# A change to a kernel

A Trainium2 kernel in raw Bass. Each change is traced through the code before it is run; then its result is given, and at the end why.

## The inputs

From the reference program:

~~~python
kernel_name = 'mk_xattn_ffn_d4_seqx_r8_10d64e'
~~~

The reference program's inputs, by name, type and shape:

~~~text
x: float32 [4, 256, 256]
ctx_1024: float32 [4, 256, 128]
fside_BxSx2_0: float32 [4, 256, 2]
L0_xattn_in_proj_w: float32 [256, 128]
L0_xattn_conv_w: float32 [256, 1, 4]
L0_xattn_conv_b: float32 [256]
L0_xattn_x_proj_w: float32 [40, 256]
L0_xattn_dt_proj_w: float32 [256, 8]
L0_xattn_dt_proj_b: float32 [256]
L0_xattn_A_log: float32 [256, 16]
L0_xattn_D: float32 [256]
L0_ffn_gate_w: float32 [8, 256]
L0_ffn_w1: float32 [8, 128, 256]
L0_ffn_w2: float32 [8, 256, 128]
L0_ffn_w3: float32 [8, 128, 256]
L0_ffn_sw1: float32 [128, 256]
L0_ffn_sw2: float32 [256, 128]
L0_ffn_sw3: float32 [128, 256]
L1_xattn_Wq: float32 [256, 256]
L1_xattn_Wkv: float32 [128, 512]
L1_xattn_Wout: float32 [256, 256]
L1_xattn_bout: float32 [256]
L1_ffn_w_fc: float32 [1024, 256]
L1_ffn_w_proj: float32 [256, 1024]
L2_xattn_Wq: float32 [128, 128]
L2_xattn_bq: float32 [128]
L2_xattn_Wk: float32 [128, 128]
L2_xattn_bk: float32 [128]
L2_ffn_norm1_w: float32 [256]
L2_ffn_norm2_w: float32 [256]
L2_ffn_wq: float32 [256, 2048]
L2_ffn_wk: float32 [256, 512]
L2_ffn_wv: float32 [256, 512]
L2_ffn_wo: float32 [2048, 256]
L2_ffn_gate_w: float32 [256, 8]
L2_ffn_w1: float32 [8, 256, 512]
L2_ffn_w3: float32 [8, 256, 512]
L2_ffn_w2: float32 [8, 512, 256]
L3_xattn_Wq: float32 [256, 2048]
L3_xattn_Wk: float32 [128, 2048]
L3_xattn_Wv: float32 [128, 2048]
L3_xattn_Wo: float32 [2048, 256]
L3_xattn_gq: float32 [128]
L3_xattn_gk: float32 [128]
L3_ffn_gate_w: float32 [64, 256]
L3_ffn_mask_up_w: float32 [8, 256, 8]
L3_ffn_gate_proj_w: float32 [8, 176, 256]
L3_ffn_up_proj_w: float32 [8, 176, 256]
L3_ffn_down_proj_w: float32 [8, 256, 176]
L3_ffn_inv_map: int32 [8, 8]
~~~

## The kernel

This version passes the check below. Parts that the changes do not touch are left out, as marked.

~~~python
from contextlib import ExitStack
import concourse.bass as bass
import numpy as np
from concourse import mybir
ALU = mybir.AluOpType
ACT = mybir.ActivationFunctionType
AX = mybir.AxisListType
F32 = mybir.dt.float32
BF16 = mybir.dt.bfloat16
I32 = mybir.dt.int32
U32 = mybir.dt.uint32
P = 128
B, S, D, C = 4, 256, 256, 128
TOK = B * S
NT = TOK // P
KD = D // P
HALF = 512
# ... lines 18 to 20 left out
class Steps:
    def __init__(self, eng, sem):
        self.eng, self.sem, self.base, self.n = eng, sem, 0, 0
    def __call__(self, ins):
        ins.then_inc(self.sem, 1)
        self.n += 1
        self.eng.wait_ge(self.sem, self.base + self.n)
    def enter(self, turn, per_turn):
        self.outer, self.per_turn = self.base + self.n, per_turn
        self.base, self.n = turn * per_turn + self.outer, 0
    def leave(self, turns):
        assert self.n == self.per_turn, (self.n, self.per_turn)
        self.base, self.n = self.outer + turns * self.per_turn, 0
# ... lines 34 to 54 left out
class Room:
    def __init__(self, tensor, size):
        self.tensor, self.size, self.at = tensor, size, 0
    def take(self, *shape, dt=F32, rows=P):
        n = int(np.prod(shape))
        words = n if dt in (F32, I32, U32) else (n + 1) // 2
        a = self.tensor[0:rows, self.at:self.at + words]
        self.at += words
        assert self.at <= self.size, (self.at, self.size)
        if dt != F32:
            a = a.bitcast(dt)
        names = " ".join(f"d{i}" for i in range(len(shape)))
# ... lines 67 to 80 stand in the diff
    step(pool.tensor_tensor(out, v, minus_half, ALU.pow))
    step(pool.tensor_tensor(h, v, minus_half, ALU.mult))
    for _ in range(1):
        step(pool.tensor_tensor(t1, out, out, ALU.mult))
        step(pool.tensor_tensor(t1, t1, h, ALU.mult))
        step(pool.tensor_tensor(t1, t1, three_halves, ALU.add))
# ... lines 87 to 95 left out
def setup(g):
    s = g.sem
    def sync(sp):
        x_t = g.d["x"].rearrange("(i p) d -> p i d", p=P)
        for h in range(2):
            sp.dma_start(g.X[:, 4 * h:4 * h + 4, :], x_t[:, 4 * h:4 * h + 4, :]).then_inc(s["x_in"], 16)
        sp.dma_start(g.CT, g.d["ctxT"]).then_inc(s["ctx_in"], 16)
    def tensor(pe):
        pe.wait_ge(s["ident"], 3)
    def gpsimd(pool):
        pool.memset(g.ident, 0.0).then_inc(s["ident"], 1)
        pool.wait_ge(s["ident"], 1)
        pool.affine_select(out=g.ident, in_=g.ident, compare_op=ALU.not_equal, fill=1.0, base=0,
                           pattern=[[-1, P]], channel_multiplier=1).then_inc(s["ident"], 1)
        pool.wait_ge(s["ident"], 2)
        pool.tensor_copy(g.identb, g.ident).then_inc(s["ident"], 1)
# ... lines 112 to 115 left out
    return dict(sync=sync, gpsimd=gpsimd, tensor=tensor)
def after_layer(g):
    count = g.done_count
    def wait(eng):
        if count:
            eng.wait_ge(g.sem["layer_done"], count)
    return {name: wait for name in ENGINES}
def recycle(g):
    s = g.sem
    def gpsimd(pool):
# ... lines 126 to 136 stand in the diff
            dve.wait_ge(s["x_in"], 32)
        for i in range(NT):
            ins = dve.bn_stats(out=g.stats[:, i, :], in_=src[:, i, :])
        step(ins)
# ... lines 141 to 179 stand in the diff
    NS, E2, DR, TAPS = 16, 2, 8, 4
    ra = g.roomA
    ra.at = 0
    g.roomB.at = 0
    rb = g.roomB
# ... lines 185 to 200 left out
    A = ra.take(E2 * NS)
# ... lines 202 to 209 left out
    def sync(sp):
        for a, name in ((w_in, "m_in"), (small, "m_small"), (w_xp, "m_xp"), (w_dt, "m_dt")):
            sp.dma_start(a, d[name]).then_inc(s["m_weights"], 16)
# ... lines 213 to 292 left out
        act.activation(y_flat, x_flat, ACT.Tanh, scale=0.5).then_inc(s["m_thz"], 1)
# ... lines 294 to 298 left out
        act.activation(e, e, ACT.Exp, scale=-1.0).then_inc(s["m_e"], 1)
# ... lines 300 to 313 left out
    def vector(dve):
        step = g.dve_steps
# ... lines 316 to 390 left out
        for b in range(4):
            dve.wait_ge(s["m_back"], b + 1)
            xs = g.X[:, 2 * b:2 * b + 2, :].rearrange("p i d -> p (i d)")
            dve.tensor_tensor(xs, xs, g.bank(b), ALU.add).then_inc(s["layer_done"], 1)
    def gpsimd(pool):
        pool.memset(zeros, 0.0).then_inc(s["m_zeros"], 1)
        pool.wait_ge(s["m_zeros"], 1)
        for r in range(3):
            pool.tensor_copy(sel[32 * r:32 * r + 32], g.ident[32 * r:32 * r + 32, 32 * r:32 * r + 32]
                             .unsqueeze(2).to_broadcast([2 * NS, 2 * NS, P])).then_inc(s["m_sel"], 1)
            pool.wait_ge(s["m_sel"], r + 1)
        with pool.Fori(0, NS) as n:
            pool.wait_ge(s["m_scanned"], n * 2 + 4)
            pool.wait_ge(s["m_c_copied"], n + 1)
# ... lines 405 to 411 stand in the diff
    E = 8
    soft = scores == "softmax"
    def tensor_logits(pe):
        pe.wait_ge(s["xt_ready"], r.xt_done)
# ... lines 416 to 432 left out
    def scalar(act):
        logits = g.ps[:, 3 * HALF:3 * HALF + NT * E]
        if not soft:
            act.wait_ge(s[pre + "logits"], 1)
            act.activation(r.a, logits, ACT.Exp, scale=-1.0).then_inc(s[pre + "exp"], 1)
        else:
            act.wait_ge(s[pre + "shift"], 1)
            act.activation(r.b, r.b, ACT.Exp).then_inc(s[pre + "exp"], 1)
        for k in range(2 * E):
            act.wait_ge(s[pre + "cb_psum"], k + 1)
            act.copy(r.cb[:, k // 2, (k % 2) * HALF:(k % 2 + 1) * HALF], g.bank(k % 2)).then_inc(s[pre + "cb"], 1)
    def vector(dve):
        step = g.dve_steps
        logits = g.ps[:, 3 * HALF:3 * HALF + NT * E]
        t3 = lambda a: a.rearrange("p (t e) -> p t e", e=E)
        pair = [P, NT, E, E]
# ... lines 449 to 486 left out
    room = g.roomA
    room.at = 0
# ... lines 489 to 491 left out
    wroom.at = g.weights_at
# ... lines 493 to 495 left out
    g.weights_at = wroom.at
    def sync(sp):
        sp.dma_start(w_gate, d["f0_gate"]).then_inc(s["f0_weights"], 16)
        for kt in range(KD):
            sp.dma_start(w_up[:, kt], d["f0_up"][:, kt]).then_inc(s["f0_weights"], 16)
        sp.dma_start(w_down, d["f0_down"]).then_inc(s["f0_weights"], 16)
# ... lines 502 to 526 left out
    def scalar(act):
        for half in range(2):
            for e in range(E):
                q = (half * E + e) % 2
                act.wait_ge(s["f0_gc"], half * E + e + 1)
                act.activation(th[:, q], gc[:, q], ACT.Tanh, scale=0.5).then_inc(s["f0_th"], 1)
    def vector(dve):
        step = g.dve_steps
# ... lines 535 to 554 left out
            dve.tensor_tensor(x4, x4, sums, ALU.add).then_inc(s["layer_done"], 1)
# ... lines 556 to 561 left out
    base = g.done_count
    g.done_count += 2
    head = norm(g)
    r.xt_done = g.xt_done
    ranked = router(g, s, "f0_", w_gate, r, "sigmoid", early=lambda pe: up(pe, 0, 0))
    return [dict(sync=sync, vector=credits)] + head + [dict(tensor=weights_in)] + ranked + [
        dict(tensor=tensor, scalar=scalar, vector=vector)]
def attn1(g):
    s, d = g.sem, g.d
    H, HD, SLOT, PARTS, ROWS = 32, 8, 64, 6, 51
    HP = H // 2
    Q_SLOTS, K_SLOTS = (4, 2, 5), (5, 1, 4)
    room = g.roomA
    room.at = 0
    aug = [room.take(NT, H, SLOT, dt=BF16) for _ in range(2)]
    spent = Room(g.roomB.tensor, 8000)
    tr = [room.take(HP, S, dt=BF16), spent.take(HP, S, dt=BF16)]
    trD = [room.take(HP, S, dt=BF16), spent.take(HP, S, dt=BF16)]
    V = room.take(NT, H, HD + 1)
# ... lines 581 to 584 left out
    w.at = g.weights_at
    w_q, w_kv, w_out = w.take(KD, D), w.take(2 * D), w.take(KD, D)
    bias = w.take(D)
    pos = w.take(NT, 2)
    g.weights_at = w.at
# ... lines 590 to 592 left out
    t1, t2 = w.take(H, HD), w.take(H, HD)
# ... lines 594 to 602 left out
    def sync(sp):
        for a, name in ((w_q, "a1_q"), (w_kv, "a1_kv"), (w_out, "a1_out"), (pos, "a1_pos")):
            sp.dma_start(a, d[name]).then_inc(s["a1_weights"], 16)
        sp.dma_start(bias, d["a1_bias"].partition_broadcast(P)).then_inc(s["a1_weights"], 16)
        sp.dma_start(raw8[:, 0:KD * 4 * D], d["f1_fc"].rearrange("p k n -> p (k n)")).then_inc(s["f1_weights"], 16)
        sp.dma_start(raw8[:, KD * 4 * D:], d["f1_proj"].rearrange("p f n -> p (f n)")).then_inc(s["f1_weights"], 16)
    def tensor(pe):
# ... lines 610 to 662 left out
            def weigh(hp):
                if hp == 0:
                    pe.wait_ge(s["a1_o_read"], t + 1)
                    pe.wait_ge(s["a1_vb"], t + 1)
                pe.wait_ge(s["a1_exp"], t * HP + hp + 1)
                for m in range(2):
                    h = 2 * hp + m
                    for kt in range(2):
                        ins = pe.matmul(g.ps[32 * (h % 4):32 * (h % 4) + HD + 1, 4 * HALF + (h // 4) * S:4 * HALF + (h // 4 + 1) * S],
                                        Vb[:, kt, h, :], PT[:, hp % 2, m, kt, :], start=(kt == 0), stop=(kt == 1))
                ins.then_inc(s["a1_pv"], 1)
# ... lines 674 to 712 left out
        for bank in range(4):
            kt, t0 = bank // 2, 4 * (bank % 2)
# ... lines 715 to 724 left out
    def scalar(act):
# ... lines 726 to 728 left out
        for u in range(2 * NT + 1):
# ... lines 730 to 737 left out
            if u:
# ... lines 739 to 742 left out
                act.copy(a[:, :, second:second + HD], res[:, (u - 1) % 2]).then_inc(s["a1_p2"], 1)
                first = (Q_SLOTS, K_SLOTS)[which][0] * HD
                src = a[:, :, first:first + HD].unsqueeze(2).to_broadcast([P, H, 2, HD])
                if which:
                    dst = a[:, :, 0:4 * HD].rearrange("p h (a b c) -> p h a b c", a=2, b=2)[:, :, :, 0, :]
                else:
                    dst = a[:, :, 0:2 * HD].rearrange("p h (a c) -> p h a c", a=2)
                act.copy(dst, src).then_inc(s["a1_dup1"], 1)
        act.sem_inc(s["a1_tr"], 2)
        act.wait_ge(s["a1_proj_read"], 2 * NT)
        def turn(t, D, A):
            def copies(k):
                which, r = (1, 0, 0)[k // 4], k % 4
                act.wait_ge(s["a1_tr_psum"], (t + 1) * 12 + k + 1)
                dst = (trD if k >= 8 else tr)[which][:, 8 * (r % 2):8 * (r % 2) + 8, (r // 2) * P:(r // 2 + 1) * P]
                act.copy(dst, g.bank(k % 2).bitcast(BF16).rearrange("p (h t) -> p h t", t=P)).then_inc(s["a1_tr"], 1)
            if D:
                act.wait_ge(s["a1_pv"], t * HP + 2)
                act.copy(Vb, V[:, tile_of(t, 0, 2), :, :]).then_inc(s["a1_vb"], 1)
            if D and A:
                act.wait_ge(s["a1_kd"], t + 1)
            for hp in range(HP):
# ... lines 765 to 767 left out
                if D:
                    act.wait_ge(s["a1_tsc"], t * HP + hp + 1)
                    act.wait_ge(s["a1_pv"], t * HP + hp + 1)
                    act.activation(PT[:, hp % 2].rearrange("p m k q -> p (m k q)"), g.ps[:, 2 * HALF:4 * HALF], ACT.Exp,
                                   scale=float(HD) ** -0.5).then_inc(s["a1_exp"], 1)
            if D:
                act.wait_ge(s["a1_pv"], t * HP + HP + 2)
                act.copy(ot.rearrange("p g q -> p (g q)"), g.ps[:, 4 * HALF:8 * HALF]).then_inc(s["a1_ot"], 1)
# ... lines 776 to 779 left out
        with act.Fori(0, B - 1) as b:
            turn(b, True, True)
        turn(B - 1, True, False)
        for bank in range(4):
            act.wait_ge(s["a1_at_psum"], bank + 1)
# ... lines 785 to 792 stand in the diff
            pool.wait_ge(s["a1_aug"], u + 1)
            pool.tensor_copy(a[:, :, 3 * HD:4 * HD], a[:, :, c:c + HD]).then_inc(s["a1_dup2"], 1)
        pool.wait_ge(s["f1_wmax"], 1)
        pool.partition_all_reduce(f1.allmax[:, 1:3], f1.amax[:, 1:3], P, bass.bass_isa.ReduceOp.max).then_inc(s["f1_allmax"], 1)
    def vector(dve):
        step = g.dve_steps
# ... lines 799 to 818 left out
        dve.wait_ge(s["a1_ones"], 3)
# ... lines 820 to 853 left out
        def turn(t, D, A):
            if D:
                part = bass.ds(t * TOK, TOK) if not isinstance(t, int) else slice(t * TOK, (t + 1) * TOK)
                inv = f1.inv_w[:, bass.ds(t, 1)] if not isinstance(t, int) else f1.inv_w[:, t:t + 1]
                step(quantise(dve, step, w8[:, part], raw8[:, part], inv, tmp[:, 0:TOK], tmp[:, TOK:]))
            if A:
                for hp in range(HP):
                    dve.wait_ge(s["a1_nat"], (t + 1) * HP + hp + 1)
                    scores = g.ps[:, 0:2 * HALF].rearrange("p (m q k) -> p m q k", m=2, k=S)
                    dve.tensor_reduce(maxneg[:, :, 2 * hp:2 * hp + 2].rearrange("p q m -> p m q"), scores, AX.X, ALU.max,
                                      negate=True).then_inc(s["a1_max_read"], 1)
# ... lines 865 to 901 left out
        for k in range(4):
            xs = g.X[:, 2 * k:2 * k + 2, :]
            dve.wait_ge(s["a1_out"], k + 1)
            step(dve.tensor_tensor(xs, xs, g.bank(4 + k).rearrange("p (i d) -> p i d", d=D), ALU.add))
            dve.tensor_tensor(xs, xs, bias.unsqueeze(1).to_broadcast([P, 2, D]), ALU.add).then_inc(s["layer_done"], 1)
    head = norm(g)
    xt_done = g.xt_done
# ... lines 909 to 922 stand in the diff
    h8 = room.take(F, TOK, dt=BF16)
# ... lines 924 to 930 stand in the diff
        pool.wait_ge(s["f1_hm"], 1)
        pool.partition_all_reduce(allmax[:, 3:4], hm, P, bass.bass_isa.ReduceOp.max).then_inc(s["f1_allmax"], 1)
    def tensor(pe):
        for half in range(2):
            pe.wait_ge(s["f1_x8"], half + 1)
            for kt in range(KD):
                for t in range(4):
                    ins = pe.transpose(g.bank(2 * half + kt).bitcast(BF16)[:, t * P:(t + 1) * P],
# ... lines 939 to 944 stand in the diff
                pe.wait_ge(s["f1_relu"], f + 1)
                for half in range(2):
                    for kt in range(KD):
# ... lines 948 to 953 stand in the diff
                pe.wait_ge(s["f1_zeroed"], 1)
                for bank in range(4):
                    pe.matmul(g.bank(bank), g.identb, zeros, start=True, stop=True)
            for i in range(NT):
                ins = pe.matmul(g.ps[:, i * D:(i + 1) * D], h8[:, f, i * P:(i + 1) * P], w8_pr[:, f, :],
# ... lines 959 to 964 stand in the diff
                act.wait_ge(s["f1_x8t_psum"], 2 * half + kt + 1)
                act.copy(x8T[:, kt, half * HALF:(half + 1) * HALF], g.bank(2 * half + kt).bitcast(BF16)[:, 0:HALF])\
                   .then_inc(s["f1_x8t"], 1)
        act.wait_ge(s["f1_prod"], 1)
        act.sem_inc(s["f1_relu"], 2)
        with act.Fori(0, F // 2) as it:
            for q in range(2):
                f = it * 2 + q
                act.wait_ge(s["f1_h_psum"], f + 1)
                act.activation(hT[:, bass.ds(f, 1), :].rearrange("p f t -> p (f t)"),
                               g.ps[:, (4 + 2 * q) * HALF:(6 + 2 * q) * HALF], ACT.Relu, scale=prod[:, 0:1]).then_inc(s["f1_relu"], 1)
        act.wait_ge(s["f1_prod"], 2)
        for f in range(F):
            if f >= 4:
                act.wait_ge(s["f1_h8"], f - 3)
# ... lines 980 to 985 stand in the diff
        dve.wait_ge(s["f1_allmax"], 2)
        step(dve.tensor_scalar(scale[:, 0:1], allmax[:, 0:1], 1 / FP8_MAX, 1e-6, ALU.mult, ALU.max))
        step(dve.reciprocal(inv[:, 0:1], scale[:, 0:1]))
# ... lines 989 to 994 left out
        dve.tensor_tensor(prod[:, 0:1], scale[:, 0:1], scale[:, 1:2], ALU.mult).then_inc(s["f1_prod"], 1)
        for f in range(F):
            dve.wait_ge(s["f1_relu"], f + 3)
            ins = dve.tensor_reduce(hmax[:, f:f + 1], hT[:, f, :], AX.X, ALU.max)
        step(ins)
        dve.tensor_reduce(hm, hmax, AX.X, ALU.max).then_inc(s["f1_hm"], 1)
        dve.wait_ge(s["f1_allmax"], 3)
        step(dve.tensor_tensor(allmax[:, 3:4], allmax[:, 3:4], allmax[:, 3:4], ALU.mult))
        step(dve.tensor_scalar(scale[:, 3:4], allmax[:, 3:4], 1 / FP8_MAX, 1e-6, ALU.mult, ALU.max))
# ... lines 1004 to 1117 stand in the diff
    KV, HQ, HD = 4, 4, P
    SCALE = float(HD) ** -0.5
    NU = HQ * B
    room = g.roomA
    room.at = 0
    g.XR = room.take(NT, D)
    qT, kT, V = room.take(HQ, TOK), room.take(TOK), room.take(NT, P)
    OT = room.take(HQ, TOK)
# ... lines 1126 to 1128 left out
    gain, mask = g.late.take(2), room.take(P, dt=BF16)
    top, total, inv = room.take(3, 2), room.take(3, 2), room.take(3, 2)
    slots = g.late.take(2, ATTN3_WORDS)
    g.attn3_end = room.at
    def parts(q):
        w, at = slots[:, q], 0
# ... lines 1135 to 1139 left out
    def sync(sp):
        for a, name in ((gain, "a3_gain"), (cos, "a3_cos"), (sin, "a3_sin")):
            sp.dma_start(a, d[name]).then_inc(s["a3_small"], 16)
        with sp.Fori(0, KV // 2) as it:
            for q in range(2):
                sp.wait_ge(s["a3_turn"], it * 2 + q + 1)
                sp.dma_start(slots[:, q], d["a3_w"][bass.ds(it * 2 + q, 1), :, :].rearrange("a p n -> (a p) n"))\
                  .then_inc(s[f"a3_w{q}"], 16)
    def gpsimd(pool):
# ... lines 1149 to 1152 left out
        with pool.Fori(0, KV) as kv:
            for r in range(5):
                dst = kT if r == 0 else qT[:, r - 1, :]
                pool.wait_ge(s["a3_turned"], kv * 5 + r + 1)
                pool.tensor_tensor(dst, ra[:, r % 2], rb[:, r % 2], ALU.add).then_inc(s["a3_rope"], 1)
    def tensor(pe):
        pe.wait_ge(s["a3_mask"], 2)
        pe.wait_ge(s["xt_ready"], xt_done)
# ... lines 1161 to 1203 left out
                def weigh(u):
                    b = u % B
                    bank = g.bank(4 + u % 2)
                    if u == 0:
                        pe.wait_ge(s["a3_proj_read"], kv * 6 + 5)
                    pe.wait_ge(s["a3_pt"], kv * NU + u + 1)
                    if u >= 2:
                        pe.wait_ge(s["a3_ot"], kv * NU + u - 1)
                    pe.matmul(bank[:, 0:S], V[:, 2 * b, :], PT[:, u % 2, 0:S], start=True, stop=False)
                    pe.matmul(bank[:, P:S], V[:, 2 * b + 1, :], PT[:, u % 2, S:3 * P], start=False, stop=True)\
                      .then_inc(s["a3_pv"], 1)
# ... lines 1215 to 1232 left out
    def scalar(act):
        with act.Fori(0, KV) as kv:
# ... lines 1235 to 1245 left out
            def exps(u):
# ... lines 1247 to 1249 left out
                for qt, (a, b) in enumerate(((0, P), (P, 3 * P))):
                    ins = act.activation(Pn[:, u % 3, a:b], g.bank(u % 3)[:, a:b], ACT.Exp, scale=SCALE,
                                         bias=top[:, u % 3, qt:qt + 1], accum_out=total[:, u % 3, qt:qt + 1])
# ... lines 1253 to 1263 left out
    def vector(dve):
        step = g.dve_steps
# ... lines 1266 to 1268 left out
        with dve.Fori(0, KV) as kv:
# ... lines 1270 to 1281 left out
            def maxima(u):
# ... lines 1283 to 1286 left out
                dve.tensor_scalar(top[:, u % 3, :], top[:, u % 3, :], SCALE, None, ALU.mult).then_inc(s["a3_top"], 1)
# ... lines 1288 to 1293 left out
            def keep(u):
                h, b = u // B, u % B
                dve.wait_ge(s["a3_pv"], kv * NU + u + 1)
                dve.tensor_copy(OT[:, h, b * S:(b + 1) * S], g.bank(4 + u % 2, S)).then_inc(s["a3_ot"], 1)
# ... lines 1298 to 1308 left out
            for k in range(4):
                dve.wait_ge(s["a3_out"], kv * 4 + k + 1)
                xs = g.XN[:, 2 * k:2 * k + 2, :].rearrange("p i d -> p (i d)")
                ins = dve.tensor_tensor(xs, xs, g.bank(6 + k % 2), ALU.add)
                ins.then_inc(s["a3_added"], 1)
            dve.wait_ge(s["a3_added"], kv * 4 + 5)
            dve.sem_inc(s["a3_turn"], 1)
            step.leave(KV)
    def credits(dve):
# ... lines 1318 to 1324 stand in the diff
    return [loads] + head + [dict(tensor=tensor, scalar=scalar, vector=vector)]
MOE3_WORDS = KD * 8 * P + 4 * D
MOE3_BLOCKS = (2 * TOK + 8 * (P - 1)) // P
def moe3(g):
    s, d = g.sem, g.d
    E, F, NB = 8, 4, MOE3_BLOCKS
    WB = 4
    GROUPS = (0, 1, 3, 8, 15, NB)
    room = g.roomA
    room.at = NT * D
    gain, w_gate = g.late.take(2), g.late.take(KD, E)
# ... lines 1336 to 1346 left out
    over, blocks, base, ends = room.take(E, E), room.take(E), room.take(E), room.take(E)
# ... lines 1348 to 1353 left out
    again.at = rows_at
# ... lines 1355 to 1357 left out
    kept.at = max(g.attn3_end, room.at)
    first, ones = kept.take(P, dt=BF16), kept.take(P, dt=BF16)
    steps_of, none = kept.take(E + NB), kept.take(D)
    xs = g.nc.dram_tensor("m3_rows", [NB * P, D], F32).ap()
# ... lines 1362 to 1365 left out
    def sync(sp):
        sp.dma_start(gain, d["m3_gain"]).then_inc(s["m3_small"], 16)
        sp.dma_start(w_gate, d["m3_gate"]).then_inc(s["m3_small"], 16)
# ... lines 1369 to 1466 left out
    def scalar(act):
# ... lines 1468 to 1470 left out
        def rows_in(b):
# ... lines 1472 to 1474 left out
            for kt in range(KD):
                act.activation(xT[:, b % 2, kt, :], g.bank(b % 2)[:, kt * P:(kt + 1) * P], ACT.Copy,
                               scale=gain[:, kt:kt + 1]).then_inc(s["m3_xt"], 1)
# ... lines 1478 to 1490 left out
    def vector(dve):
        step = g.dve_steps
        pair = [P, NT, E, E]
# ... lines 1494 to 1518 left out
        before = g.ps[:, 2 * HALF:2 * HALF + NT * E].rearrange("p (t e) -> p t e", e=E)
# ... lines 1520 to 1530 left out
        dve.tensor_scalar(table, table_e, float(E - 1), None, ALU.min).then_inc(s["m3_table"], 1)
# ... lines 1532 to 1550 left out
        for i in range(NT):
            dve.wait_ge(s[f"m3_got{i}"], 32)
            step(dve.scalar_tensor_tensor(g.X[:, i, :], got[:, 0, i, :], weight[:, 0, i:i + 1], g.X[:, i, :],
                                          ALU.mult, ALU.add))
            ins = dve.scalar_tensor_tensor(g.X[:, i, :], got[:, 1, i, :], weight[:, 1, i:i + 1], g.X[:, i, :],
                                           ALU.mult, ALU.add)
# ... lines 1557 to 1563 stand in the diff
A4_QKV, A4_O = KD * P + 2 * P, D
def attn4(g):
    s, d = g.sem, g.d
    H, HD = 16, P
    SCALE = float(HD) ** -0.5
    room = g.roomA
    room.at = 0
    norm_k, norm_q = room.take(2, NT, P), room.take(2, NT, P)
    kT, qT, V, OT = (room.take(2, TOK) for _ in range(4))
    sq = room.take(2, NT, P)
    Pn, PT = room.take(3, 2, S), room.take(2, 2, S)
    top, total, inv = room.take(3, 2), room.take(3, 2), room.take(3, 2)
# ... lines 1576 to 1580 left out
    PAIRS = ((0, 1), (6, 7))
# ... lines 1582 to 1587 left out
    def sync(sp):
        sp.dma_start(gains, d["a4_gains"]).then_inc(s["a4_small"], 16)
        def heads(n):
            for q in range(2):
                sp.wait_ge(s["a4_v_psum"], n * 2 + q + 1)
                sp.dma_start(w_qkv[:, q], d["a4_qkv"][bass.ds(n * 2 + q, 1), :, :].rearrange("a p n -> (a p) n"))\
                  .then_inc(s[f"a4_wqkv{q}"], 16)
        def outs(n):
            sp.wait_ge(s["a4_out"], n * 4 + 1)
            sp.dma_start(w_o, d["a4_o"][bass.ds(n, 1), :, :].rearrange("a p n -> (a p) n")
                         .rearrange("p (q n) -> p q n", q=2)).then_inc(s["a4_wo"], 16)
        heads(0)
        with sp.Fori(0, H // 2 - 1) as it:
            heads(it + 1)
            outs(it)
        outs(H // 2 - 1)
# ... lines 1604 to 1676 left out
            def weigh(n):
                q, b = n // B, n % B
                if b == 0:
                    pe.wait_ge(s["a4_v"], t * 2 + q + 1)
                pe.wait_ge(s["a4_pt"], t * 8 + n + 1)
                if n:
                    pe.wait_ge(s["a4_ot"], t * 8 + n)
                for kt in range(2):
                    ins = pe.matmul(g.bank(5, S), V[:, q, (2 * b + kt) * P:(2 * b + kt + 1) * P], PT[:, n % 2, kt, :],
                                    start=(kt == 0), stop=(kt == 1))
                ins.then_inc(s["a4_pv"], 1)
# ... lines 1688 to 1761 left out
        step = Steps(pool, s["a4_pool_steps"])
# ... lines 1763 to 1776 left out
        step = g.dve_steps
# ... lines 1778 to 1826 left out
        dve.sem_inc(s["layer_done"], 1)
# ... lines 1828 to 1834 left out
    head = norm(g)
    xt_done = g.xt_done
# ... lines 1837 to 1841 left out
def ffn5(g):
# ... lines 1843 to 1845 left out
    ROWS = (REST, P)
    room = g.roomA
    room.at = 0
# ... lines 1849 to 1868 left out
    def sync(sp):
        sp.dma_start(w_gate, d["f5_gate"]).then_inc(s["f5_small"], 16)
        sp.dma_start(first_mu, d["f5_mu0"]).then_inc(s["f5_small"], 16)
        sp.dma_start(idx_i, d["f5_inv"].partition_broadcast(E)).then_inc(s["f5_small"], 16)
        with sp.Fori(0, G // 2) as it:
            for q in range(2):
                sp.wait_ge(s["f5_down"], (it * 2 + q + 1) * NU)
                sp.dma_start(slots[:, q], d["f5_w"][bass.ds(it * 2 + q, 1), :, :].rearrange("a p n -> (a p) n"))\
                  .then_inc(s[f"f5_w{q}"], 16)
# ... lines 1878 to 1912 left out
        for kt in range(KD):
# ... lines 1914 to 1951 left out
    def scalar(act):
        act.wait_ge(s["f5_shifted"], 1)
        flat2 = lambda a: a.rearrange("p a b -> p (a b)")
        act.activation(flat2(sc), flat2(sc), ACT.Exp).then_inc(s["f5_exp"], 1)
        act.wait_ge(s["f5_weT_psum"], 1)
        act.copy(weT, g.ps[0:E, 0:TOK]).then_inc(s["f5_weT"], 1)
        def spread(k):
            act.wait_ge(s["f5_cb_psum"], k + 1)
            act.copy(cb[:, k // 2, (k % 2) * HALF:(k % 2 + 1) * HALF], g.bank(6 + k % 2)).then_inc(s["f5_cb"], 1)
        for k in range(4):
            spread(k)
        act.wait_ge(s["f5_shifted"], 2)
        act.activation(flat2(soft), flat2(soft), ACT.Exp).then_inc(s["f5_exp"], 1)
        for k in range(4, 2 * G):
            spread(k)
        act.wait_ge(s["f5_softT_psum"], 1)
        act.copy(softT, g.ps[0:E, 0:TOK]).then_inc(s["f5_softT"], 1)
        with act.Fori(0, G) as n:
            for u in range(NU):
                act.wait_ge(s["f5_up_psum"], n * NU + u + 1)
                act.wait_ge(s["f5_h"], n * NU + u + 1)
                m = ROWS[u % 2]
                act.activation(th[0:m, u % 2], g.bank(4 + 2 * (u % 2), rows=m), ACT.Tanh, scale=0.5).then_inc(s["f5_th"], 1)
    def gpsimd(pool):
        pool.iota(row.bitcast(I32), [[0, 1]], base=0, channel_multiplier=1).then_inc(s["f5_row"], 1)
    def vector(dve):
        step = g.dve_steps
# ... lines 1979 to 2024 left out
        for kt in range(KD):
# ... lines 2026 to 2051 left out
        for k in range(4):
            xs = g.X[:, 2 * k:2 * k + 2, :].rearrange("p i d -> p (i d)")
            dve.tensor_tensor(xs, xs, g.bank(k), ALU.add).then_inc(s["layer_done"], 1)
    def credits(dve):
        dve.sem_inc(s["f5_down"], 2 * NU)
    g.done_count += 4
    head = norm(g)
    xt_done = g.xt_done
    return [dict(sync=sync, vector=credits)] + head + [dict(gpsimd=gpsimd, tensor=tensor, scalar=scalar, vector=vector)]
LAYERS = (mamba, ffn0, attn1, ffn1, attn2, recycle, attn3, moe3, attn4, ffn5,)
# ... lines 2062 to 2068 stand in the diff
        own = sb("own", 2 * NT * D + KD * TOK + TOK + P + P // 2 + 240)
        g.X = own.take(NT, D)
        g.XN = own.take(NT, D)
        g.XT = own.take(KD, TOK)
        g.CT = own.take(TOK)
        g.ident = own.take(P)
        g.identb = own.take(P, dt=BF16)
        g.stats = own.take(NT, 6)
        g.before = own.take(8, 8)
        g.mv = own.take(NT, 2)
        g.f1 = Bundle()
        g.f1.amax, g.f1.allmax, g.f1.scale, g.f1.inv, g.f1.inv_w = (own.take(4) for _ in range(5))
        g.var, g.rstd, g.t8a, g.t8b = (own.take(NT) for _ in range(4))
        g.roomA = sb("roomA", 25600)
        g.roomB = sb("roomB", 18900)
        g.late = Room(g.roomB.tensor, 18900)
        g.late2 = Room(g.roomB.tensor, 18900)
        g.late2.at = 11600
        psum = ctx.enter_context(nc.psum_tensor("psum", [P, 8 * HALF], F32))
        g.ps = psum
        g.bank = lambda b, n=HALF, rows=P: psum[0:rows, b * HALF:b * HALF + n]
        g.dve_steps = Steps(nc.vector, g.sem["dve_steps"])
        g.done_count = 0
        g.weights_at = 1200
# ... lines 2093 to 2095 left out
        def finish_sync(sp):
            sp.wait_ge(g.sem["layer_done"], g.done_count)
            sp.dma_start(out.rearrange("(i p) d -> p i d", p=P), g.X).then_inc(g.sem["out_stored"], 16)
            sp.wait_ge(g.sem["out_stored"], 16)
        parts.append(dict(sync=finish_sync))
        block = ctx.enter_context(nc.Block())
        @block.sync
        def _(sp):
# ... lines 2104 to 2107 left out
        def _(act):
# ... lines 2109 to 2112 left out
        def _(dve):
# ... lines 2114 to 2117 left out
        def _(pool):
# ... lines 2119 to 2122 left out
        def _(pe):
# ... lines 2124 to 2198 left out
~~~

## The check

Each version is built for the chip and then run in the instruction-level simulator with its race detector on. The run must end, and the outputs must be finite and agree with the reference within bounds. A version can fail by a data race, a semaphore race, a deadlock, NaN or inf, wrong values, a read of memory that it has not written, or a refusal by the build. The simulator fills memory that was never written with NaN and refuses most reads of bytes that still belong to an earlier tile. The race detector takes semaphore waits and drains, with what follows from them, as order. Queue order serves between TensorE's matmuls and transposes, except in the row-tile case below; on another engine it does not order a compute instruction's write after an earlier compute instruction's read, whatever the distance. It also counts as data races, when nothing orders them, two engines on one PSUM bank and 32-partition quadrant, reads included; two matmuls from different row tiles of one tiling mode into one bank and quadrant; and two Pool instructions in which different Q7 cores both read or both write the same 16 partitions, the cores being counted from each operand's start partition. A wait on an engine's compute instruction covers its earlier compute instructions. Most reads of SBUF or PSUM bytes last written under another tensor's name are refused, padding included.

## Change 1, to the kernel above

~~~diff
--- before.py
+++ after.py
@@ -67,14 +67,6 @@
         if len(shape) == 1:
             return a
         return a.rearrange(f"p ({names}) -> p {names}", **{f"d{i}": shape[i] for i in range(1, len(shape))})
-def rsqrt_steps(dve, step, out, v, t1, t2, eps, src=None):
-    step(dve.tensor_scalar(v, v if src is None else src, eps, None, ALU.add))
-    step(dve.tensor_scalar(out.bitcast(I32), v.bitcast(I32), -0.5, float(0x5F3759DF), ALU.mult, ALU.add))
-    for _ in range(3):
-        step(dve.tensor_tensor(t1, out, out, ALU.mult))
-        step(dve.scalar_tensor_tensor(t2, t1, -0.5, v, ALU.mult, ALU.mult))
-        step(dve.scalar_tensor_tensor(out, t2, 1.5, out, ALU.add, ALU.mult))
-RSQRT_STEPS = 11
 def rsqrt_steps_pool(pool, step, out, v, t1, h, consts):
     minus_half, three_halves, eps = (consts[:, k] for k in range(3))
     step(pool.tensor_tensor(v, v, eps, ALU.add))
@@ -126,11 +118,28 @@
         pool.sem_clear(s.numbers)
         pool.sem_inc(s["recycled"], 1)
     return [dict(gpsimd=gpsimd)] + [{name: lambda eng: eng.wait_ge(s["recycled"], 1)} for name in ENGINES]
-def norm(g, transposed=True, src=None, dst=None, rms=False, gain=None):
+def rsqrt_two(dve, step, out, v, t1, t2, eps, src):
+    K = 3 / 8
+    step(dve.tensor_scalar(v, src, eps, None, ALU.add))
+    step(dve.tensor_scalar(out.bitcast(I32), v.bitcast(I32), -0.5, float(0x5F3759DF), ALU.mult, ALU.add))
+    step(dve.tensor_tensor(t1, out, out, ALU.mult))
+    step(dve.tensor_tensor(t2, t1, v, ALU.mult))
+    step(dve.scalar_tensor_tensor(t1, t2, -10 / 3, t2, ALU.add, ALU.mult))
+    step(dve.scalar_tensor_tensor(out, t1, 5.0, out, ALU.add, ALU.mult))
+    step(dve.tensor_tensor(t1, out, out, ALU.mult))
+    step(dve.scalar_tensor_tensor(t2, t1, -0.5 * K ** 3, v, ALU.mult, ALU.mult))
+    return dve.scalar_tensor_tensor(out, t2, 1.5 * K, out, ALU.add, ALU.mult)
+def norm(g, transposed=True, src=None, dst=None, rms=False, gain=None, gain_in=None, alone=False):
     s, n = g.sem, g.n_norm
     g.n_norm += 1
     src = g.X if src is None else src
     dst = g.XN if dst is None else dst
+    OWN = NT if alone else 5
+    own0, tail0 = g.n_own, g.n_tail
+    g.n_own += OWN
+    g.n_tail += NT - OWN
+    g_tr = g.n_xt
+    eps = 1e-5
     def vector(dve):
         step = g.dve_steps
         if n == 0:
@@ -141,39 +150,70 @@
         for i in range(NT):
             ins = dve.bn_aggr(out=g.mv[:, i, :], in_=g.stats[:, i, :])
         step(ins)
+        mean, var = g.mv[:, :, 0], g.mv[:, :, 1]
         if rms:
-            step(dve.tensor_tensor(g.t8a, g.mv[:, :, 0], g.mv[:, :, 0], ALU.mult))
-            step(dve.tensor_tensor(g.var, g.mv[:, :, 1], g.t8a, ALU.add))
-        rsqrt_steps(dve, step, g.rstd, g.var, g.t8a, g.t8b, 1e-5, src=None if rms else g.mv[:, :, 1])
-        for i in range(NT):
+            step(dve.tensor_tensor(g.t8a, mean, mean, ALU.mult))
+            step(dve.tensor_tensor(g.var, var, g.t8a, ALU.add))
+        ins = rsqrt_two(dve, step, g.rstd, g.var, g.t8a, g.t8b, eps, g.var if rms else var)
+        if rms or alone:
+            ins.then_inc(s["norm_rstd"], 1)
+            dve.wait_ge(s["norm_rstd"], n + 1)
+        else:
+            step(ins)
+            dve.scalar_tensor_tensor(g.t8b, mean, -1.0, g.rstd, ALU.mult, ALU.mult).then_inc(s["norm_rstd"], 1)
+        for i in range(OWN):
             if rms:
                 ins = dve.tensor_scalar(dst[:, i, :], src[:, i, :], g.rstd[:, i:i + 1], None, ALU.mult)
             else:
-                ins = dve.tensor_scalar(dst[:, i, :], src[:, i, :], g.mv[:, i, 0:1], g.rstd[:, i:i + 1],
+                ins = dve.tensor_scalar(dst[:, i, :], src[:, i, :], mean[:, i:i + 1], g.rstd[:, i:i + 1],
                                         ALU.subtract, ALU.mult)
             ins.then_inc(s["norm_ready"], 1)
-        dve.wait_ge(s["norm_ready"], NT * (n + 1))
+        if transposed:
+            if gain is not None:
+                dve.wait_ge(*gain_in)
+            for k in (1, 3):
+                dve.wait_ge(s["xt_psum"], 4 * g_tr + k + 1)
+                xt = xt_at(k)
+                if gain is None:
+                    ins = dve.tensor_copy(xt, g.bank(k))
+                else:
+                    ins = dve.tensor_scalar(xt, g.bank(k), gain[:, k % 2:k % 2 + 1], None, ALU.mult)
+                ins.then_inc(s["xt_first" if k == 1 else "xt_ready"], 1)
+        dve.wait_ge(s["norm_ready"], own0 + OWN)
+        dve.wait_ge(s["norm_tail"], tail0 + NT - OWN)
+    def xt_at(k):
+        return g.XT[:, k % 2, (k // 2) * HALF:(k // 2 + 1) * HALF]
     def tensor(pe):
-        for bank in range(4):
-            kt, t0 = bank // 2, 4 * (bank % 2)
-            pe.wait_ge(s["norm_ready"], NT * n + t0 + 4)
+        for k in range(4):
+            kt, t0 = k % 2, 4 * (k // 2)
+            pe.wait_ge(s["norm_ready"], own0 + (4 if t0 == 0 else OWN))
+            if t0:
+                pe.wait_ge(s["norm_tail"], tail0 + NT - OWN)
             for t in range(4):
-                ins = pe.transpose(g.bank(bank)[:, t * P:(t + 1) * P], dst[:, t0 + t, kt * P:(kt + 1) * P], g.ident)
+                ins = pe.transpose(g.bank(k)[:, t * P:(t + 1) * P], dst[:, t0 + t, kt * P:(kt + 1) * P], g.ident)
             ins.then_inc(s["xt_psum"], 1)
     def scalar(act):
-        for bank in range(4):
-            act.wait_ge(s["xt_psum"], 4 * g_tr + bank + 1)
-            xt = g.XT[:, bank // 2, (bank % 2) * HALF:(bank % 2 + 1) * HALF]
-            if gain is None:
-                ins = act.copy(xt, g.bank(bank))
+        act.wait_ge(s["norm_rstd"], n + 1)
+        for i in range(OWN, NT):
+            if rms:
+                ins = act.activation(dst[:, i, :], src[:, i, :], ACT.Copy, scale=g.rstd[:, i:i + 1])
             else:
-                ins = act.activation(xt, g.bank(bank), ACT.Copy, scale=gain[:, bank // 2:bank // 2 + 1])
-            ins.then_inc(s["xt_ready"], 1)
+                ins = act.activation(dst[:, i, :], src[:, i, :], ACT.Identity, scale=g.rstd[:, i:i + 1], bias=g.t8b[:, i:i + 1])
+            ins.then_inc(s["norm_tail"], 1)
+        if transposed:
+            for k in (0, 2):
+                act.wait_ge(s["xt_psum"], 4 * g_tr + k + 1)
+                if gain is None:
+                    ins = act.copy(xt_at(k), g.bank(k))
+                else:
+                    ins = act.activation(xt_at(k), g.bank(k), ACT.Copy, scale=gain[:, k % 2:k % 2 + 1])
+                ins.then_inc(s["xt_first" if k == 0 else "xt_ready"], 1)
+    if alone:
+        return dict(vector=vector)
     if not transposed:
-        return [dict(vector=vector)]
-    g_tr = g.n_xt
+        return [dict(vector=vector, scalar=scalar)]
     g.n_xt += 1
-    g.xt_done = 4 * g.n_xt
+    g.xt_done = 2 * g.n_xt
     return [dict(vector=vector, tensor=tensor, scalar=scalar)]
 def mamba(g):
     s, d = g.sem, g.d
@@ -405,7 +445,7 @@
             pool.wait_ge(s["m_added1"], n + 1)
             pool.tensor_tensor(hC[:, 1, :], h[:, 1, :], c_all, ALU.mult).then_inc(s["m_hc1"], 1)
     g.done_count += 4
-    gate_norm = norm(g, transposed=False)[0]["vector"]
+    gate_norm = norm(g, transposed=False, alone=True)["vector"]
     return [dict(sync=sync, gpsimd=gpsimd)] + [
         dict(tensor=tensor, scalar=scalar, vector=vector)]
 def router(g, s, pre, w_gate, r, scores, early=lambda pe: None):
@@ -785,8 +825,10 @@
             act.copy(g.XT[:, bank // 2, (bank % 2) * HALF:(bank % 2 + 1) * HALF], g.bank(bank)).then_inc(s["a1_at"], 1)
     def gpsimd(pool):
         pool.memset(V[:, :, :, HD:], 1.0).then_inc(s["a1_ones"], 1)
-        pool.memset(aug[0][:, :, :, PARTS * HD:], 0.0).then_inc(s["a1_ones"], 1)
-        pool.memset(aug[1][:, :, :, PARTS * HD:], 1.0).then_inc(s["a1_ones"], 1)
+        pair_of_ones = 1.0 + 0x3F80 * 2.0 ** -23
+        for a, pair in ((aug[0], 0.0), (aug[1], pair_of_ones)):
+            words = a.rearrange("p t h c -> p (t h c)").bitcast(F32).rearrange("p (t h c) -> p t h c", t=NT, h=H)
+            pool.memset(words[:, :, :, PARTS * HD // 2:], pair).then_inc(s["a1_ones"], 1)
         for u in range(2 * NT):
             a = aug[u % 2][:, u // 2]
             c = (Q_SLOTS, K_SLOTS)[u % 2][1] * HD
@@ -909,14 +951,15 @@
     g.done_count += 4
     return [dict(sync=sync, gpsimd=gpsimd)] + head + [dict(tensor=tensor, scalar=scalar, vector=vector)]
 def ffn1(g):
-    s = g.sem
+    s, d = g.sem, g.d
     F = 4 * D // P
     f1 = g.f1
     amax, allmax, scale, inv = f1.amax, f1.allmax, f1.scale, f1.inv
     room = g.roomA
     room.at = 0
     hT = room.take(F, TOK)
-    tmp1, tmp2 = room.take(4, TOK), room.take(4, TOK)
+    tmp1, tmp2 = room.take(4, TOK), room.take(2, TOK)
+    x_at = room.at
     x8, x8T = room.take(NT, D, dt=BF16), room.take(KD, TOK, dt=BF16)
     w8_fc = g.f1_w8[:, 0:KD * 4 * D].rearrange("p (k n) -> p k n", k=KD)
     w8_pr = g.f1_w8[:, KD * 4 * D:].rearrange("p (f n) -> p f n", f=F)
@@ -924,7 +967,33 @@
     hmax = room.take(F)
     hm, prod = room.take(1), room.take(2)
     zeros = room.take(HALF, dt=BF16)
+    qT, kT = room.take(TOK), room.take(TOK)
+    prob = room.take(NT, S)
+    top, total, t_inv = room.take(NT), room.take(NT), room.take(NT)
+    spent = Room(room.tensor, x_at + 2 * TOK)
+    spent.at = x_at
+    g.a2_attT = attT = spent.take(B, 2, S)
+    w = g.roomB
+    w.at = g.weights_at
+    w_qk, bias = w.take(2, C), w.take(2)
+    g.weights_at = w.at
     flat = lambda a: a.rearrange("p a b -> p (a b)")
+    def sync(sp):
+        sp.dma_start(w_qk, d["a2_qk"]).then_inc(s["a2_weights"], 16)
+        sp.dma_start(bias, d["a2_bias"]).then_inc(s["a2_weights"], 16)
+    def tensor_qk(pe):
+        pe.wait_ge(s["a2_weights"], 32)
+        for k in range(4):
+            pe.matmul(g.bank(4 + k), w_qk[:, k // 2, :], g.CT[:, (k % 2) * HALF:(k % 2 + 1) * HALF],
+                      start=True, stop=True).then_inc(s["a2_qk_psum"], 1)
+    def scalar_qk(act):
+        act.wait_ge(s["a2_weights"], 32)
+        for k in range(4):
+            act.wait_ge(s["a2_qk_psum"], k + 1)
+            act.activation((qT, kT)[k // 2][:, (k % 2) * HALF:(k % 2 + 1) * HALF], g.bank(4 + k), ACT.Identity,
+                           bias=bias[:, k // 2:k // 2 + 1]).then_inc(s["a2_qk"], 1)
+    def energy(i, n=1):
+        return g.ps[:, 4 * HALF + i * S:4 * HALF + (i + n) * S]
     def gpsimd(pool):
         pool.wait_ge(s["f1_amax"], 1)
         pool.partition_all_reduce(allmax[:, 0:1], amax[:, 0:1], P, bass.bass_isa.ReduceOp.max).then_inc(s["f1_allmax"], 1)
@@ -939,6 +1008,7 @@
                                        x8[:, 4 * half + t, kt * P:(kt + 1) * P], g.identb)
                 ins.then_inc(s["f1_x8t_psum"], 1)
         pe.wait_ge(s["f1_x8t"], 4)
+        pe.wait_ge(s["a2_qk"], 4)
         with pe.Fori(0, F // 2) as it:
             for q in range(2):
                 f = it * 2 + q
@@ -948,6 +1018,12 @@
                         ins = pe.matmul(g.bank(4 + 2 * q + half), w8_fc[:, kt, bass.ds(f * P, P)],
                                         x8T[:, kt, half * HALF:(half + 1) * HALF], start=(kt == 0), stop=(kt == KD - 1))
                 ins.then_inc(s["f1_h_psum"], 1)
+        pe.wait_ge(s["f1_relu"], F + 2)
+        for i in range(NT):
+            b = i // 2
+            ins = pe.matmul(energy(i), qT[:, i * P:(i + 1) * P], kT[:, b * S:(b + 1) * S], start=True, stop=True)
+            if i % 4 == 3:
+                ins.then_inc(s["a2_energy"], 1)
         for f in range(F):
             pe.wait_ge(s["f1_h8"], f + 1)
             if f == 0:
@@ -959,6 +1035,13 @@
                                 start=False, stop=False, skip_group_check=True)
                 if f == F - 1 and i % 2:
                     ins.then_inc(s["f1_out"], 1)
+        for b in range(B):
+            pe.wait_ge(s["a2_prob"], 2 * b + 2)
+            for nt in range(2):
+                for t in range(2):
+                    ins = pe.transpose(g.bank(4 + b)[:, nt * S + t * P:nt * S + (t + 1) * P],
+                                       prob[:, 2 * b + t, nt * P:(nt + 1) * P], g.ident)
+            ins.then_inc(s["a2_tr"], 1)
     def scalar(act):
         for half in range(2):
             for kt in range(KD):
@@ -980,6 +1063,17 @@
             act.activation(tmp1[:, f % 4], hT[:, f, :], ACT.Square).then_inc(s["f1_squared"], 1)
             act.wait_ge(s["f1_squared"], f + 1)
             act.activation(tmp1[:, f % 4], tmp1[:, f % 4], ACT.Copy, scale=inv[:, 3:4]).then_inc(s["f1_scaled"], 1)
+            if f >= 3:
+                for i in ((0, 1), (2, 3), (4, 5), (6,), (7,))[f - 3]:
+                    act.wait_ge(s["a2_top"], i // 4 + 1)
+                    act.activation(prob[:, i, :], energy(i), ACT.Exp, bias=top[:, i:i + 1],
+                                   accum_out=total[:, i:i + 1]).then_inc(s["a2_exp"], 1)
+        act.wait_ge(s["a2_inv"], 1)
+        for i in range(NT):
+            act.activation(prob[:, i, :], prob[:, i, :], ACT.Copy, scale=t_inv[:, i:i + 1]).then_inc(s["a2_prob"], 1)
+        for b in range(B):
+            act.wait_ge(s["a2_tr"], b + 1)
+            act.copy(attT[:, b].rearrange("p n l -> p (n l)"), g.bank(4 + b)).then_inc(s["a2_attT"], 1)
     def vector(dve):
         step = g.dve_steps
         dve.tensor_reduce(amax[:, 0:1], flat(g.XN), AX.X, ALU.max, apply_absolute_value=True).then_inc(s["f1_amax"], 1)
@@ -1004,114 +1098,49 @@
         step(dve.reciprocal(inv[:, 3:4], scale[:, 3:4]))
         step(dve.tensor_tensor(prod[:, 1:2], scale[:, 2:3], scale[:, 3:4], ALU.mult))
         dve.sem_inc(s["f1_prod"], 1)
+        for k in range(2):
+            dve.wait_ge(s["a2_energy"], k + 1)
+            dve.tensor_reduce(top[:, 4 * k:4 * k + 4], energy(4 * k, 4).rearrange("p (i l) -> p i l", l=S), AX.X, ALU.max,
+                              negate=True).then_inc(s["a2_top"], 1)
         for f in range(F):
-            t1, t2 = tmp1[:, f % 4], tmp2[:, f % 4]
+            t1, t2 = tmp1[:, f % 4], tmp2[:, f % 2]
             dve.wait_ge(s["f1_scaled"], f + 1)
             step(dve.tensor_scalar(t2.bitcast(U32), t1.bitcast(U32), 0x7F800000, None, ALU.bitwise_and))
             step(dve.tensor_scalar(t2, t2, LOW, 1.5 * 2 ** 20, ALU.max, ALU.mult))
             step(dve.tensor_tensor(t1, t1, t2, ALU.add))
             dve.tensor_tensor(h8[:, f, :], t1, t2, ALU.subtract).then_inc(s["f1_h8"], 1)
+        dve.wait_ge(s["a2_exp"], NT)
+        dve.reciprocal(t_inv, total).then_inc(s["a2_inv"], 1)
         for k in range(4):
             dve.wait_ge(s["f1_out"], k + 1)
             xs = g.X[:, 2 * k:2 * k + 2, :].rearrange("p i d -> p (i d)")
             ins = dve.scalar_tensor_tensor(xs, g.bank(k), prod[:, 1:2], xs, ALU.mult, ALU.add)
         ins.then_inc(s["layer_done"], 1)
     g.done_count += 1
-    return norm(g, transposed=False) + [
+    return [dict(sync=sync, tensor=tensor_qk, scalar=scalar_qk)] + norm(g, transposed=False) + [
         dict(gpsimd=gpsimd, tensor=tensor, scalar=scalar, vector=vector)]
 def attn2(g):
-    s, d = g.sem, g.d
-    room = g.roomA
-    room.at = 0
-    qT, kT = room.take(TOK), room.take(TOK)
-    prob = room.take(2, 2, S)
-    attT = room.take(2, 2, S)
-    top, total, inv = room.take(NT), room.take(NT), room.take(NT)
-    w = g.roomB
-    w.at = g.weights_at
-    w_qk, bias = w.take(2, C), w.take(2)
-    g.weights_at = w.at
-    def sync(sp):
-        sp.dma_start(w_qk, d["a2_qk"]).then_inc(s["a2_weights"], 16)
-        sp.dma_start(bias, d["a2_bias"]).then_inc(s["a2_weights"], 16)
+    s, attT = g.sem, g.a2_attT
     def tensor(pe):
-        pe.wait_ge(s["a2_weights"], 32)
-        for k in range(4):
-            pe.matmul(g.bank(4 + k), w_qk[:, k // 2, :], g.CT[:, (k % 2) * HALF:(k % 2 + 1) * HALF],
-                      start=True, stop=True).then_inc(s["a2_qk_psum"], 1)
-    def tensor2(pe):
-        pe.wait_ge(s["xt_ready"], xt_done)
-        pe.wait_ge(s["a2_qk"], 4)
-        def energies(b):
-            if b:
-                pe.wait_ge(s["a2_exp"], 2 * b)
-            for t in range(2):
-                i = 2 * b + t
-                pe.matmul(g.bank(t, S), qT[:, i * P:(i + 1) * P], kT[:, b * S:(b + 1) * S],
-                          start=True, stop=True).then_inc(s["a2_energy"], 1)
-        energies(0)
+        pe.wait_ge(s["a2_attT"], B)
+        for i in range(NT):
+            b = i // 2
+            if i % 4 == 0:
+                pe.wait_ge(s[("xt_first", "xt_ready")[i // 4]], xt_done)
+            for kt in range(2):
+                ins = pe.matmul(g.ps[:, 4 * HALF + i * S:4 * HALF + (i + 1) * S], g.XT[:, kt, i * P:(i + 1) * P], attT[:, b, kt, :],
+                                start=(kt == 0), stop=(kt == 1))
+            if i % 2:
+                ins.then_inc(s["a2_out"], 1)
+    def vector(dve):
         for b in range(B):
-            if b + 1 < B:
-                energies(b + 1)
-            if b:
-                pe.wait_ge(s["a2_attT"], b)
-            pe.wait_ge(s["a2_prob"], 2 * b + 2)
-            for nt in range(2):
-                for t in range(2):
-                    ins = pe.transpose(g.bank(2 + nt)[:, t * P:(t + 1) * P], prob[:, b % 2, t, nt * P:(nt + 1) * P], g.ident)
-            ins.then_inc(s["a2_tr"], 1)
-            pe.wait_ge(s["a2_attT"], b + 1)
-            for lt in range(2):
-                i = 2 * b + lt
-                bank = 4 + 2 * (b % 2) + lt
-                if b >= 2:
-                    pe.wait_ge(s["layer_done"], base + i - 3)
-                for kt in range(2):
-                    ins = pe.matmul(g.bank(bank, S), g.XT[:, kt, i * P:(i + 1) * P], attT[:, b % 2, kt, :],
-                                    start=(kt == 0), stop=(kt == 1))
-                ins.then_inc(s["a2_out"], 1)
-    def scalar(act):
-        for k in range(4):
-            act.wait_ge(s["a2_qk_psum"], k + 1)
-            act.activation((qT, kT)[k // 2][:, (k % 2) * HALF:(k % 2 + 1) * HALF], g.bank(4 + k), ACT.Identity,
-                           bias=bias[:, k // 2:k // 2 + 1]).then_inc(s["a2_qk"], 1)
-    def scalar2(act):
-        for i in range(NT):
-            b, t = i // 2, i % 2
-            act.wait_ge(s["a2_top"], i + 1)
-            if b >= 2:
-                act.wait_ge(s["a2_tr"], b - 1)
-            act.activation(prob[:, b % 2, t, :], g.bank(t, S), ACT.Exp, bias=top[:, i:i + 1],
-                           accum_out=total[:, i:i + 1]).then_inc(s["a2_exp"], 1)
-    def vector(dve):
-        step = g.dve_steps
-        def weigh(i):
-            dve.wait_ge(s["a2_exp"], i + 1)
-            step(dve.reciprocal(inv[:, i:i + 1], total[:, i:i + 1]))
-            p = prob[:, (i // 2) % 2, i % 2, :]
-            dve.tensor_scalar(p, p, inv[:, i:i + 1], None, ALU.mult).then_inc(s["a2_prob"], 1)
-        def finish(b):
-            dve.wait_ge(s["a2_tr"], b + 1)
-            for nt in range(2):
-                ins = dve.tensor_copy(attT[:, b % 2, nt, :], g.bank(2 + nt, S))
-            ins.then_inc(s["a2_attT"], 1)
-            for lt in range(2):
-                i = 2 * b + lt
-                dve.wait_ge(s["a2_out"], i + 1)
-                dve.tensor_tensor(g.X[:, i, :], g.X[:, i, :], g.bank(4 + 2 * (b % 2) + lt, S), ALU.add).then_inc(s["layer_done"], 1)
-        for b in range(B):
-            for t in range(2):
-                i = 2 * b + t
-                dve.wait_ge(s["a2_energy"], i + 1)
-                dve.tensor_reduce(top[:, i:i + 1], g.bank(t, S), AX.X, ALU.max, negate=True).then_inc(s["a2_top"], 1)
-            weigh(2 * b)
-            weigh(2 * b + 1)
-            finish(b)
-    base = g.done_count
-    g.done_count += NT
+            dve.wait_ge(s["a2_out"], b + 1)
+            xs = g.X[:, 2 * b:2 * b + 2, :].rearrange("p i d -> p (i d)")
+            dve.tensor_tensor(xs, xs, g.bank(4 + b), ALU.add).then_inc(s["layer_done"], 1)
+    g.done_count += B
     head = norm(g)
     xt_done = g.xt_done
-    return [dict(sync=sync, tensor=tensor, scalar=scalar)] + head + [dict(tensor=tensor2, scalar=scalar2, vector=vector)]
+    return head + [dict(tensor=tensor, vector=vector)]
 ATTN3_WORDS = KD * 4 * P + 2 * KD * P + 4 * D
 def attn3(g):
     s, d = g.sem, g.d
@@ -1318,7 +1347,7 @@
         dve.sem_inc(s["a3_turn"], 2)
         dve.sem_inc(s["a3_added"], 1)
         dve.sem_inc(s["a3_rope"], 1)
-    head = norm(g, transposed=False) + norm(g, src=g.XN, dst=g.XR, rms=True, gain=gain)
+    head = norm(g, transposed=False) + norm(g, src=g.XN, dst=g.XR, rms=True, gain=gain, gain_in=(s["a3_small"], 48))
     xt_done = g.xt_done
     loads = dict(sync=sync, gpsimd=gpsimd, scalar=lambda act: act.wait_ge(s["a3_small"], 48),
                  vector=credits)
@@ -1557,7 +1586,7 @@
             if i % 2 == 1:
                 ins.then_inc(s["layer_done"], 1)
     g.done_count += 4
-    head = norm(g, src=g.XN, dst=g.XR, rms=True, gain=gain)
+    head = norm(g, src=g.XN, dst=g.XR, rms=True, gain=gain, gain_in=(s["m3_small"], 32))
     xt_done = g.xt_done
     early = dict(sync=sync, gpsimd=gpsimd, scalar=lambda act: act.wait_ge(s["m3_small"], 32))
     return [early] + head + [dict(tensor=tensor, scalar=scalar, vector=vector)]
@@ -2062,7 +2091,7 @@
 def program(nc, d, out, layers):
     with ExitStack() as ctx:
         g = Bundle()
-        g.nc, g.d, g.n_norm, g.n_xt = nc, d, 0, 0
+        g.nc, g.d, g.n_norm, g.n_xt, g.n_own, g.n_tail = nc, d, 0, 0, 0, 0
         g.sem = Semaphores(lambda name: ctx.enter_context(nc.semaphore(name)))
         def sb(name, words):
             return Room(ctx.enter_context(nc.sbuf_tensor(name, [P, words], F32)), words)
~~~

### Trace

1. Hunks in order.
   - `rsqrt_steps` and `RSQRT_STEPS` go.
   - `rsqrt_two` comes. `norm` is split: tiles 0-4 on DVE and 5-7 on ACT, new semaphores `norm_rstd`, `norm_tail`, `xt_first`, new counters `n_own`, `n_tail`. Transposed banks 0, 2 are copied by ACT and 1, 3 by DVE. `xt_done` becomes 2 per norm.
   - mamba calls it with `alone=True`.
   - attn1 memsets the `aug` tails as F32 words.
   - ffn1 shrinks `tmp2` to 2 slots and takes in attn2's projections, energies (banks 4-7), softmax and `attT`.
   - attn2 keeps the norm, the output matmuls and the adds.
   - attn3 and moe3 pass `gain_in`. `program` initialises the counters.

2. `rsqrt_two` arithmetic. With s = v·y², the lines give t1 = s² - 10s/3 and out = y(s² - 10s/3 + 5). Times K = 3/8 that is y(15/8 - 10s/8 + 3s²/8), the third-order step. So out holds y1/K. The last line gives out(1.5K - 0.5K³·v·out²) = y1(1.5 - 0.5·v·y1²). A start error of about 3.4% falls to about 1e-4, then to about 1e-8. The values hold. Every instruction but the last is stepped, and each caller branch steps or waits on the last.

3. Is `rstd` or `t8b` stale for ACT? `t8b = -mean*rstd` is written after `step(ins)` and increments `norm_rstd`; ACT waits `n + 1`. Identity gives x·rstd - mean·rstd. In the rms branch DVE increments and waits itself. The next norm's DVE writes to `rstd` come after `dve.wait_ge(s["norm_tail"], tail0 + NT - OWN)`, so write-after-read is ordered too.

4. Counts. mamba alone: own 0 to 8, tail 0 (its wait is met at zero). Next norm: own0 = 8, tail0 = 0; PE waits 12 for tiles 0-3, then 13 and tail 3. The one after: own0 = 13, tail0 = 3. A transposed norm gives `xt_psum` 4, `xt_first` 2 (k=0 ACT, k=1 DVE) and `xt_ready` 2 (k=2 ACT, k=3 DVE).

5. Does a reader waiting only for `xt_ready` see k=0 and k=1? Value 2 needs both engines' second copies, and a wait on an engine's compute instruction covers its earlier compute instructions. So all of XT and all reads of banks 0-3 are covered. Could a later norm's increment fill an earlier count? ACT's next copy depends on the next `norm_rstd`, which DVE gives after its own k=3. There is no such mix. Layout: k%2 = kt and k//2 = half, in both `tensor` and `xt_at`, and gain uses k%2.

6. Possible cycle: DVE waits on `xt_psum` inside norm. PE needs `norm_ready` and `norm_tail`; ACT needs `norm_rstd`. All precede DVE's wait. `gain_in` waits on a DMA with no dependence. In attn3 two norms chain: the second reads XN tiles 5-7 that ACT wrote. DVE waited `norm_tail` before its bn_stats, and ACT waits the second `norm_rstd`, so ACT's own read-after-write is ordered through DVE.

7. `aug` memset. 48 bf16 is 24 words of 32 per head; the tail is 8 words. 1.0 + 0x3F80·2^-23 has bits 0x3F803F80, two bf16 ones. Three increments of `a1_ones` remain, matching `dve.wait_ge(s["a1_ones"], 3)`.

8. roomA in ffn1, in words: hT 8192, tmp1 4096, tmp2 2048, x8 1024, x8T 1024 = 16384; h8 4096 = 20480; 8+1+2+256 = 20747; qT, kT 2048 = 22795; prob 2048 = 24843; 24 more = 24867. That is 99468 bytes against 102400, so it fits. `attT` takes 2048 words at x_at, exactly x8 plus x8T. Their last readers are PE's transposes and up matmuls, long before `a2_tr`, on which ACT waits. The unprinted x8 quantise lines use scratch not shown here; x8 is 2048 elements, which `tmp2` can still hold.

9. Early projections. `tensor_qk` writes banks 4-7 after attn1's `layer_done`, whose increments follow DVE's reads of those banks. The up loop then waits `a2_qk` 4. CT's arrival wait is in lines not shown, and the move is past three finished layers. `w_qk` keeps its address and its DMA its place among SP's DMAs, though SP now issues it before ffn1 instead of after it.

10. Energies. PE waits `f1_relu` 10 = 2 credits + 8, so ACT has read all of banks 4-7. Tiles 0-3 fill banks 4-5, then `a2_energy` 1; tiles 4-7 fill banks 6-7, then 2. Is DVE's max together with ACT's exp on one bank? ACT waits `a2_top` `i // 4 + 1`, so DVE has left that pair. Two `start=True` in one bank clear bits only, and each matmul is complete alone.

11. ACT/DVE interleave. f=3: exps 0, 1; f=4: 2, 3; f=5: 4, 5; f=6: 6; f=7: 7. DVE makes both `a2_top` before h8 of f=0, from matmuls that need only relu. At f=7 ACT waits `f1_h8` 4, already possible with scaled 4. DVE waits `a2_exp` 8 after h8 8, which needs scaled 8, issued before exp 7. Nothing waits in a circle.

12. `tmp2[:, f % 2]`: the subtract of f=0 reads slot 0, and f=2 overwrites it. The steps of f=1 are waited and cover that subtract. Ordered.

13. Softmax tail. `t_inv` waits for eight exps; ACT's in-place scaling waits `a2_inv`, which carries its own exps. PE waits `a2_prob` 2b+2, so bank 4+b has no reader left. ACT copies bank 4+b after `a2_tr` b+1. Transposes go to nt·256 + t·128, which is `attT[b, nt, l]`, the old layout.

14. ffn1's `layer_done` now comes before its attT copies may end. attn2's norm uses banks 0-3 and XN, free by then. Its matmuls wait `a2_attT` 4, so banks 4-7 are free; b=0 to 3 use `a2_out` 1 to 4, matching `done_count += B`. X adds follow `norm_tail`.

15. Recycle clears `s.numbers` between attn2 and attn3, while `norm_rstd`, `norm_tail` and `xt_first` keep running counts, as `norm_ready` did. Which names are kept is decided in lines not shown. Cleared new names would hang attn3's norm. That no hidden line still calls `rsqrt_steps` is likewise not shown. Neither can be settled.

16. Forecast: no printed line yields a fault. The riskiest access is ACT's exp and PE's transposes on banks 4-7, closed by `act.wait_ge(s["a2_top"], i // 4 + 1)` and `pe.wait_ge(s["a2_prob"], 2 * b + 2)`. The remaining doubt is the recycled set, a deadlock if it bites. A pass is expected.

Verdict before the run: it passes the check (chance of passing: 73 in 100).

### Result

The version passed the check. It also gave the right result on a Trainium2 chip.

## Why change 1 passed

A near version failed with a data race:

~~~text
RaceCondition: Single-core race (core 0)
READ(roomB) without proper synchronization with prior op WRITE(roomB) that updates twice_used_0 to 16, but this READ only waited on twice_used_0 >= 0 since its last clear or decrement (64 increments before that are not counted). The prior op is SDMA packets on HWDGE queue of SP (qSPDynamicHW) engines 0,1,2,3,4,5,6,7,8,9,10,11,12,13,14,15 (#27 on engine 0).
[cut]
~~~

From that version to this one:

~~~diff
--- before.py
+++ after.py
@@ -130,5 +130,5 @@
     step(dve.scalar_tensor_tensor(t2, t1, -0.5 * K ** 3, v, ALU.mult, ALU.mult))
     return dve.scalar_tensor_tensor(out, t2, 1.5 * K, out, ALU.add, ALU.mult)
-def norm(g, transposed=True, src=None, dst=None, rms=False, gain=None, alone=False):
+def norm(g, transposed=True, src=None, dst=None, rms=False, gain=None, gain_in=None, alone=False):
     s, n = g.sem, g.n_norm
     g.n_norm += 1
@@ -170,4 +170,6 @@
             ins.then_inc(s["norm_ready"], 1)
         if transposed:
+            if gain is not None:
+                dve.wait_ge(*gain_in)
             for k in (1, 3):
                 dve.wait_ge(s["xt_psum"], 4 * g_tr + k + 1)
@@ -1346,5 +1348,5 @@
         dve.sem_inc(s["a3_added"], 1)
         dve.sem_inc(s["a3_rope"], 1)
-    head = norm(g, transposed=False) + norm(g, src=g.XN, dst=g.XR, rms=True, gain=gain)
+    head = norm(g, transposed=False) + norm(g, src=g.XN, dst=g.XR, rms=True, gain=gain, gain_in=(s["a3_small"], 48))
     xt_done = g.xt_done
     loads = dict(sync=sync, gpsimd=gpsimd, scalar=lambda act: act.wait_ge(s["a3_small"], 48),
@@ -1585,5 +1587,5 @@
                 ins.then_inc(s["layer_done"], 1)
     g.done_count += 4
-    head = norm(g, src=g.XN, dst=g.XR, rms=True, gain=gain)
+    head = norm(g, src=g.XN, dst=g.XR, rms=True, gain=gain, gain_in=(s["m3_small"], 32))
     xt_done = g.xt_done
     early = dict(sync=sync, gpsimd=gpsimd, scalar=lambda act: act.wait_ge(s["m3_small"], 32))
~~~

The easiest break is the new DVE read of `gain`. Before this change only ACT applied it, behind `act.wait_ge(s["m3_small"], 32)` or `act.wait_ge(s["a3_small"], 48)`. Now DVE scales banks 1 and 3 with `gain[:, k % 2:k % 2 + 1]`, and `gain` lies in roomB, filled by a DMA from SP.

Bank 1 carries no order from ACT. PE transposes tiles 0-3 after `norm_ready` alone, which DVE increments; only `k` = 2 and 3 wait for `norm_tail`. So `xt_psum` for `k` = 1 says nothing of the DMA. `dve.wait_ge(*gain_in)` supplies the order, with totals that match three and two DMAs of 16.

The near version lacks that wait. Its message names a roomB read against SP DMA packets, with the semaphore awaited only at 0. The pair is moe3's `gain` load and DVE's bank 1 read, because only attn3 and moe3 pass `gain` and in attn3 the first norm's `norm_tail` wait already gives DVE an order after ACT's `a3_small` wait. The name behind `twice_used_0` is not printed.

The deciding rule: by the DMA skill page, data has landed once the full increment has been awaited; and another engine's wait helps only if a chain leads from it.

The trace in hindsight. The forecast was right. The deciding access was only brushed: step 6 says "`gain_in` waits on a DMA with no dependence", which settles deadlock but never asks what orders DVE's first read of `gain`. Step 16 names banks 4-7 as the riskiest access instead. The recount agrees: 24867 words or 99468 bytes, `norm_ready` 12 and 13, `f1_relu` 10. Steps 8, 9 and 15 leaned on left-out lines (x8 scratch, CT's arrival, recycled names and callers of `rsqrt_steps`); the pass settles these for the check, and the chip run gave the right result.

To carry over. When part of an engine's work moves to a second engine, list every operand the moved instruction reads, DMA-loaded constants included, and find the wait or chain of waits that reaches the new engine before its first read.
